# Transformer block: group norm, deformable attention, GEGLU, self-attention and mixture of experts

A Trainium2 kernel in raw Bass, and a series of changes to it. Each change is traced through the code, then its result is given.

The kernel processes 1024 tokens of 128 channels as 8 tiles of 128. It runs group norm and an input projection, deformable sampling attention over 8 heads, a GEGLU layer, self-attention with 8 heads, and a mixture of 16 experts. Each engine has its own instruction stream in one block, and counted semaphores with explicit `wait_ge` calls are the only order between engines. The tensor engine writes the eight banks of `ps`; the scalar and vector engines empty them, and GpSimd builds constants and hat-shaped interpolation weights in SBUF. Many buffers serve more than one purpose, for example `prod` lies on `hat_y` and `prob_t` on `wk3`, and credits such as `HOT_CREDIT` let the pipelined loops start.

## The inputs

The reference program's inputs, by name, type and shape:

~~~text
x: float32 [4, 128, 16, 16]
L0_conv_gn_g: float32 [128]
L0_conv_gn_b: float32 [128]
L0_conv_pin_w: float32 [128, 128]
L0_conv_pin_b: float32 [128]
L0_conv_ln1_g: float32 [128]
L0_conv_ln1_b: float32 [128]
L0_conv_vproj_w: float32 [128, 128]
L0_conv_vproj_b: float32 [128]
L0_conv_mvp_w: float32 [128, 128]
L0_conv_mvp_b: float32 [128]
L0_conv_soff_w: float32 [128, 128]
L0_conv_soff_b: float32 [128]
L0_conv_attw_w: float32 [128, 64]
L0_conv_attw_b: float32 [64]
L0_conv_mop_w: float32 [128, 128]
L0_conv_mop_b: float32 [128]
L0_conv_dout_w: float32 [128, 128]
L0_conv_dout_b: float32 [128]
L0_conv_ln3_g: float32 [128]
L0_conv_ln3_b: float32 [128]
L0_conv_geglu_w: float32 [128, 1024]
L0_conv_geglu_b: float32 [1024]
L0_conv_dense_w: float32 [512, 128]
L0_conv_dense_b: float32 [128]
L0_conv_pout_w: float32 [128, 128]
L0_conv_pout_b: float32 [128]
L1_attn_wq: float32 [128, 128]
L1_attn_wk: float32 [128, 128]
L1_attn_wv: float32 [128, 128]
L1_attn_wproj: float32 [128, 128]
L1_ffn_gate_weight: float32 [16, 128]
L1_ffn_w1: float32 [16, 512, 128]
L1_ffn_w2: float32 [16, 128, 512]
~~~

## The kernel

This version passes the check below. Parts that the changes do not touch are left out, as marked.

~~~python
from contextlib import ExitStack
import concourse.bass as bass
from concourse import mybir
ALU = mybir.AluOpType
ACT = mybir.ActivationFunctionType
AX_X = mybir.AxisListType.X
F32 = mybir.dt.float32
BF16 = mybir.dt.bfloat16
F32R = mybir.dt.float32r
U32 = mybir.dt.uint32
I32 = mybir.dt.int32
P = 128
B, C, HW = 4, 128, 256
T = B * HW
TILES = T // P
HALF = T // 2
NH, DH, NP = 8, 16, 8
HP = NH * NP
GROUPS = 8
NK = 3
PARTS = 3
AH, AD = 8, 16
HROWS = 64
SPLIT = 3 * AD
PAIRS = AH // 2
E, TOPK, F = 16, 2, 512
FT = F // P
GE = 4
EPS = 1e-5
ROUND = 1.5 * 2 ** 23
def columns(**widths):
    at, where = 0, {}
    for name, n in widths.items():
        where[name] = (at, at + n)
        at += n
    return where, at
WAT, WTOTAL = columns(pin=C, vprojT=C, mvp=C, mopT=C, dout=C, soff=2 * HP, attw=HP,
                      geglu=2 * GE * P, denseT=GE * P, pout=C, wq=AH * HROWS, wk=AH * HROWS, wv=C, wproj=C, gate=E)
VAT, VTOTAL = columns(gn_g=1, gn_b=1, ln1_g=1, ln1_b=1, vproj_b=1, mop_b=1,
                      ln3_g=1, ln3_b=1, geglu_b=2 * GE, dense_b=1)
RAT, RTOTAL = columns(mvp_b=C, soff_b=2 * HP, attw_b=HP, pin_b=C, dout_b=C, pout_b=C)
def build(nc, x, weights, vectors, rows, w1_t, w2_t, out):
    with ExitStack() as ctx:
        def sb(name, shape, dt=F32):
            return ctx.enter_context(nc.sbuf_tensor(name, shape, dt))
        def sem(name):
            return ctx.enter_context(nc.semaphore(name))
        ps = ctx.enter_context(nc.psum_tensor("ps", [P, 8, 512], F32))
# ... lines 49 to 78 left out
        def W(name):
            a, b = WAT[name]
            return w_sb[:, a:b]
        def V(name, j=0):
            a, _ = VAT[name]
            return v_sb[:, a + j:a + j + 1]
        def R(name):
            a, b = RAT[name]
            return r_sb[:, a:b]
        def tok(name):
            return sb(name, [P, TILES, C])
# ... lines 90 to 147 left out
        val_r = arena[:, at_r:at_r + n_val].rearrange("r (b h k d) -> r b h k d", b=B, h=NH, k=NK)
        prod = hat_y[:, :, :, :].rearrange("q k t r -> q (k t r)").rearrange(
            "q (s b n d) -> q s b n d", s=2, b=2, d=DH)
        msda = sb("msda", [P, TILES, NH, DH])
# ... lines 152 to 158 left out
        nmax_t = sb("nmax_t", [AH, 2, HW], F32R)
        prob_t = wk3[:, :, :, :].rearrange("q t n k -> q (t n k)")[:, 0:2 * 2 * HW].rearrange(
            "k (s c) -> k s c", s=2)
        o_raw = proj[:, :, :].rearrange("q t n -> q (t n)")[:, 0:2 * HW]
        inv_sum = sb("inv_sum", [P, 2, AH])
        o_tok = msda
# ... lines 165 to 184 left out
        z2_l = t0_k[:, :, :].rearrange("c t k -> c (t k)")
        silu_junk = y_half[:, :, :].bitcast(BF16).rearrange("f a b -> f (a b)")
        h_sum = sb("h_sum", [P, E, FT])
        h_mean = sb("h_mean", [P, 2, FT])
        h_col = sb("h_col", [P, 2, FT, E])
        y_mean = sb("y_mean", [E, P])
        def sems(names):
            return [sem(n) for n in names.split()]
        ld_x = [sem(f"ld_x{b}") for b in range(B)]
        ld_v, ld_r, ld_wa, ld_wb, ld_wc, ld_w2 = sems("ld_v ld_r ld_wa ld_wb ld_wc ld_w2")
        ld_w1 = sems("ld_w1_even ld_w1_odd")
        stored, pool_step, dve_step, consts, sel_ready, dve_consts = sems(
            "stored pool_step dve_step consts sel_ready dve_consts")
        bias_ready, = sems("bias_ready")
        gn_moments, gn_grouped, gn_varied, gn_stded, xn_ready = sems(
            "gn_moments gn_grouped gn_varied gn_stded xn_ready")
        pin_mm, t0_ready, fuse_mm, fuse_ready = sems("pin_mm t0_ready fuse_mm fuse_ready")
        lns = {n: {k: sem(f"{n}_{k}") for k in ("var", "std", "rstd", "norm", "turned", "out")}
               for n in ("ln1", "ln3", "lna", "lnf")}
        proj_mm, proj_ready, val_mm, val_ready, val_p0, val_r1, val_p1 = sems(
            "proj_mm proj_ready val_mm val_ready val_p0 val_r1 val_p1")
        y_halved, pair_ready, sq_ready, logit_sub, logit_exp, x_sided, hat_x_ready, rest_ready, y_sided, hat_y_ready = sems(
            "y_halved pair_ready sq_ready logit_sub logit_exp x_sided hat_x_ready rest_ready y_sided hat_y_ready")
        terms_ready, terms_mm, terms_t_ready, wk3_ready = sems("terms_ready terms_mm terms_t_ready wk3_ready")
        dist_mm, hot_ready, g_ready, g_free, prod_free = sems("dist_mm hot_ready g_ready g_free prod_free")
        msda_mm, msda_c_ready, out_mm, t1_ready, t1_mm, t1_c_ready = sems(
            "msda_mm msda_c_ready out_mm t1_ready t1_mm t1_c_ready")
        gate_mm, lin_mm, gelu_ready, ff_ready, x1_mm, x1_ready = sems(
            "gate_mm lin_mm gelu_ready ff_ready x1_mm x1_ready")
        qk_mm, high_ready, qk_ready, v_mm, v_ready, v_zeroed, v_placed = sems(
            "qk_mm high_ready qk_ready v_mm v_ready v_zeroed v_placed")
        sc_mm, nmax_ready, nt_mm, nmax_t_ready, st_mm, prob_ready, pv_mm = sems(
            "sc_mm nmax_ready nt_mm nmax_t_ready st_mm prob_ready pv_mm")
        o_raw_ready, turn_mm = sems("o_raw_ready turn_mm")
        inv_ready, o_ready, ot_mm, o_c_ready, ap_mm, x2_ready, x2_mm, x2_c_ready = sems(
            "inv_ready o_ready ot_mm o_c_ready ap_mm x2_ready x2_mm x2_c_ready")
        lg_mm, gap_ready, e2_ready, route_ready, rt_mm, route_t_ready, cnt_mm = sems(
            "lg_mm gap_ready e2_ready route_ready rt_mm route_t_ready cnt_mm")
        z2_parted, w1h_ready, w1_parted, mb_mm, xm_ready, h_mm, h_used = sems(
            "z2_parted w1h_ready w1_parted mb_mm xm_ready h_mm h_used")
        hmean_ready, hcol_ready, y_mm, y_ready, moe_mm, y_out_ready = sems(
            "hmean_ready hcol_ready y_mm y_ready moe_mm y_out_ready")
        def half(t, h):
            return t[:, h * HALF:(h + 1) * HALF]
        def four(t, h):
            return t[:, 4 * h:4 * h + 4, :].rearrange("k t c -> k (t c)")
        def rows4(t):
            return t.unsqueeze(1).to_broadcast([P, 4, P])
        def proj_ps(h):
            return ps[:, 4 * h:4 * h + 2, :].rearrange("k a (t n) -> k (a t) n", t=2)[:, :, 0:3 * HP]
        def val_ps(b):
            return ps[:, (6, 7, 2, 3)[b], 0:NK * C]
        def psum4(bank):
            return ps[:, bank, :].rearrange("k (t c) -> k t c", t=4)
        HOT_CREDIT, G_CREDIT, FREE_CREDIT, H_CREDIT, Y_CREDIT, O_CREDIT = 2, 3, 2, 2 * FT, 2, 1
        block = ctx.enter_context(nc.Block())
        @block.sync
        def _(sp):
            a, b1 = WAT["mvp"][1], WAT["attw"][1]
            for b in range(B):
                sp.dma_start(x_sb[:, b * HW:(b + 1) * HW], x[b]).then_inc(ld_x[b], 16)
            sp.dma_start(v_sb[:, :], vectors).then_inc(ld_v, 16)
            sp.dma_start(w_sb[:, 0:a], weights[:, 0:a]).then_inc(ld_wa, 16)
            sp.dma_start(r_sb[:, :], rows.to_broadcast([P, RTOTAL])).then_inc(ld_r, 16)
            sp.dma_start(w_sb[:, a:b1], weights[:, a:b1]).then_inc(ld_wb, 16)
            sp.dma_start(w_sb[:, b1:], weights[:, b1:]).then_inc(ld_wc, 16)
            for n in range(2):
                sp.dma_start(w1_sb[:, n, :], w1_t[n]).then_inc(ld_w1[n], 16)
            sp.wait_ge(g_ready, 4 * NH + G_CREDIT)
            sp.dma_start(w2_sb, w2_t).then_inc(ld_w2, 16)
            with sp.Fori(0, E // 2 - 1) as i:
                for n in range(2):
                    sp.wait_ge(w1_parted, 2 * i + n + 1)
                    sp.dma_start(w1_sb[:, n, :], w1_t[bass.ds(2 * i + 2 + n, 1)].rearrange("e d f -> (e d) f")).then_inc(
                        ld_w1[n], 16)
            for h in range(2):
                sp.wait_ge(y_out_ready, h + 1)
                sp.dma_start(out[2 * h:2 * h + 2].rearrange("b c l -> c b l"),
                             half(y_out, h).rearrange("c (b l) -> c b l", b=2)).then_inc(stored, 16)
            sp.wait_ge(stored, 32)
        @block.gpsimd
        def _(pool):
            nc.gpsimd.memset(one_c[:, :], 1.0)
            nc.gpsimd.memset(ident[:, :], 0.0).then_inc(pool_step, 1)
            nc.gpsimd.memset(group_mean[:, :], GROUPS / C).then_inc(pool_step, 1)
            pool.wait_ge(pool_step, 2)
            gm = group_mean[:, :].rearrange("c (g i) -> c g i", g=GROUPS)
            per = C // GROUPS
            nc.gpsimd.affine_select(out=gm, in_=gm, compare_op=ALU.is_ge, fill=0.0, base=0,
                                    pattern=[[-per, GROUPS], [0, per]], channel_multiplier=1).then_inc(pool_step, 1)
            pool.wait_ge(pool_step, 3)
            nc.gpsimd.affine_select(out=gm, in_=gm, compare_op=ALU.is_ge, fill=0.0, base=per - 1,
                                    pattern=[[per, GROUPS], [0, per]], channel_multiplier=-1).then_inc(consts, 1)
            nc.gpsimd.affine_select(out=ident[:, :], in_=ident[:, :], compare_op=ALU.not_equal, fill=1.0,
                                    base=0, pattern=[[-1, P]], channel_multiplier=1).then_inc(consts, 1)
            nc.gpsimd.iota(row_i[:, :], pattern=[[0, 1]], base=0, channel_multiplier=1).then_inc(consts, 1)
            nc.gpsimd.iota(expert_i[:, :], pattern=[[1, E]], base=0, channel_multiplier=0).then_inc(consts, 1)
            nc.gpsimd.iota(own_i[:, :, :], pattern=[[1, E], [-1, E]], base=0, channel_multiplier=0).then_inc(consts, 1)
            nc.gpsimd.memset(terms[:, :, :, :, :], 0.0).then_inc(consts, 1)
            nc.gpsimd.affine_select(out=ident_less[:, :], in_=one_c[:, 0:1].to_broadcast([P, P]), compare_op=ALU.is_equal,
                                    fill=0.0, base=0, pattern=[[-1, P]], channel_multiplier=1).then_inc(pool_step, 1)
            pool.wait_ge(pool_step, 4)
            nc.gpsimd.memset(ident_less[:, P - 1:P], 0.0).then_inc(consts, 1)
            s3 = sel[:, :, :, :].rearrange("k h p j -> k (h p) j")
            nc.gpsimd.iota(s3, pattern=[[0, 4 * NP], [-2, P]], base=0, channel_multiplier=0,
                           allow_small_or_imprecise_dtypes=True).then_inc(sel_ready, 1)
            for k, (op, fill) in enumerate([(ALU.is_equal, 0.0), (ALU.not_equal, 1.0), (ALU.not_equal, 1.0)]):
                pool.wait_ge(sel_ready, k + 1)
                nc.gpsimd.affine_select(out=sel[:, :, :, :], in_=sel[:, :, :, :], compare_op=op, fill=fill, base=-NP * k,
                                        pattern=[[-32, 4], [-1, NP], [0, P]], channel_multiplier=1).then_inc(sel_ready, 1)
            def hat(out, at, k, spare, sided, ready, n):
                nc.gpsimd.tensor_scalar(out, at, 1.0 - k, 1.0, ALU.add, ALU.min)
                nc.gpsimd.tensor_scalar(spare, at, float(-k), 0.0, ALU.add, ALU.max).then_inc(sided, 1)
                pool.wait_ge(sided, n + 1)
                nc.gpsimd.tensor_tensor(out, out, spare, ALU.subtract).then_inc(ready, 1)
            pool.wait_ge(proj_ready, 4)
            hat(hat_x[:, :, :], proj[:, :, 0:HP], 0, hat_y[:, 0, :, :], x_sided, hat_x_ready, 0)
            pool.wait_ge(hat_x_ready, 1)
            pool.wait_ge(rest_ready, 1)
            for k in range(NK):
                hat(hat_y[:, k, :, :], y_rest[:, :, :], k, hat_y[:, k + 1, :, :] if k + 1 < NK else y_half[:, :, :],
                    y_sided, hat_y_ready, k)
                pool.wait_ge(hat_y_ready, k + 1)
            pool.wait_ge(x1_mm, TILES)
            for slot in range(2):
                nc.gpsimd.memset(v_wide[:, slot, :, :, :], 0.0).then_inc(v_zeroed, 1)
                pool.wait_ge(v_zeroed, slot + 1)
                for i in range(4):
                    nc.gpsimd.memset(v_wide[:, slot, :, i::4, 32 * i + AD:32 * i + AD + 1], 1.0)
            def place_values(b, slot):
                for i in range(4):
                    ins = nc.gpsimd.tensor_tensor(
                        v_wide[:, slot, :, i::4, 32 * i:32 * i + AD],
                        v_k[:, bass.ds(2 * b, 2), :].rearrange("k t (h d) -> k t h d", h=AH)[:, :, i::4, :],
                        one_c[:, 0:1].unsqueeze(2).unsqueeze(3).to_broadcast([P, 2, 2, AD]), ALU.mult)
                ins.then_inc(v_placed, 1)
            pool.wait_ge(v_ready, 2)
            place_values(0, 0)
            place_values(1, 1)
            with pool.Fori(1, B // 2) as i:
                for n in range(2):
                    pool.wait_ge(pv_mm, 2 * AH * i + AH * n - AH + FREE_CREDIT)
                    place_values(2 * i + n, n)
            nc.gpsimd.memset(chosen_b[:, :, :], 0.0).then_inc(pool_step, 1)
            for h in range(2):
                pool.wait_ge(lns["lnf"]["out"], h + 1)
                nc.gpsimd.tensor_copy(half(z2_h, h).bitcast(F32R), half(z2, h)).then_inc(z2_parted, 1)
            for h in range(2):
                pool.wait_ge(z2_parted, h + 1)
                nc.gpsimd.tensor_tensor(half(z2_l, h), half(z2, h), half(z2_h, h), ALU.subtract).then_inc(z2_parted, 1)
            with pool.Fori(0, E // 2) as i:
                for n in range(2):
                    pool.wait_ge(ld_w1[n], 16 * i + 16)
                    pool.wait_ge(h_mm, 2 * FT * i + FT * n + FT)
                    nc.gpsimd.tensor_tensor(w1_h[:, n, :], w1_sb[:, n, :],
                                            one_c[:, 0:1].to_broadcast([P, F]), ALU.mult).then_inc(w1h_ready, 1)
                    pool.wait_ge(w1h_ready, 2 * i + n + 1)
                    nc.gpsimd.tensor_tensor(w1_l[:, n, :], w1_sb[:, n, :], w1_h[:, n, :].bitcast(F32),
                                            ALU.subtract).then_inc(w1_parted, 1)
        CONSTS = 7
        VALUE_ORDER = (2, 3, 0, 1)
        @block.scalar
        def _(act):
            def ln_std_of(s, halves=(0, 1)):
                for h in halves:
                    act.wait_ge(s["var"], h + 1)
                    nc.scalar.activation(ln_std[:, 4 * h:4 * h + 4], ln_mv[:, 4 * h:4 * h + 4, 1], ACT.Sqrt,
                                         bias=eps_c[:, 0:1]).then_inc(s["std"], 1)
            def ln_out(s, bank, dst, gain=1.0, bias=0.0):
                for h in range(2):
                    act.wait_ge(s["turned"], 4 * (h + 1))
                    nc.scalar.activation(half(dst, h), ps[:, bank + h, :], ACT.Identity,
                                         scale=gain, bias=bias).then_inc(s["out"], 1)
            act.wait_ge(dve_consts, 1)
            act.wait_ge(gn_varied, 1)
            nc.scalar.activation(gn_std[:, :], gn_var[:, :], ACT.Sqrt, bias=eps_c[:, 0:1]).then_inc(gn_stded, 1)
            for h in range(2):
                ln_std_of(lns["ln1"], (h,))
                nc.scalar.activation(four(t0_k, h), ps[:, h, :], ACT.Copy).then_inc(t0_ready, 1)
            act.wait_ge(fuse_mm, 1)
            nc.scalar.activation(fused[:, :, :].rearrange("c n k -> c (n k)"), ps[:, 4, :], ACT.Copy).then_inc(fuse_ready, 1)
            act.wait_ge(fuse_mm, 2)
            nc.scalar.activation(w_dp[:, :, :].rearrange("c n k -> c (n k)"), ps[:, 5, :], ACT.Copy).then_inc(fuse_ready, 1)
            nc.scalar.activation(b_dp[:, :], ps[:, 6, 0:P], ACT.Copy).then_inc(fuse_ready, 1)
            act.wait_ge(ld_v, 16)
            ln_out(lns["ln1"], 2, q_c, V("ln1_g"), V("ln1_b"))
            for h in range(2):
                act.wait_ge(y_halved, h + 1)
                for j in range(2):
                    t = 4 * h + 2 * j
                    nc.scalar.activation(proj[:, t:t + 2, :], proj_ps(h)[:, 2 * j:2 * j + 2, :], ACT.Copy).then_inc(
                        proj_ready, 1)
            act.wait_ge(pair_ready, 1)
            nc.scalar.activation(pair_sq[:, :, :], pair[:, :, :], ACT.Square).then_inc(sq_ready, 1)
            def value_rows(s, b):
                return s[:, b, :, :, :].rearrange("r h k d -> r k h d")
            def first_part(n, b):
                act.wait_ge(val_mm, n + 1)
                nc.scalar.activation(value_rows(val_p[0], b), val_ps(b).rearrange("r (k h d) -> r k h d", k=NK, h=NH),
                                     ACT.Copy).then_inc(val_p0, 1)
            for n, b in enumerate(VALUE_ORDER[:3]):
                first_part(n, b)
            for g in range(2):
                act.wait_ge(terms_mm, TILES * (g + 1))
                nc.scalar.activation(terms_t[:, g, :], ps[:, g, :].bitcast(BF16), ACT.Copy).then_inc(terms_t_ready, 1)
            first_part(3, VALUE_ORDER[3])
            def one_hots(i, u, which=range(NP // 2)):
                act.wait_ge(g_ready, 4 * i + 2 * u + 1)
                for c in which:
                    act.wait_ge(dist_mm, 8 * i + 4 * u + c + 1)
                    nc.scalar.activation(hot[:, u, 2 * c:2 * c + 2, :, :],
                                         ps[:, 2 * (c % 2):2 * (c % 2) + 2, :].rearrange("r p (b q) -> r p b q", b=B),
                                         ACT.Relu, scale=-1.0, bias=one_less_sq[:, 0:1]).then_inc(hot_ready, 1)
            one_hots(0, 0, range(0, 2))
            act.wait_ge(val_r1, B)
            nc.scalar.activation(val_p[1], val_r, ACT.Copy).then_inc(val_p1, 1)
            one_hots(0, 0, range(2, 4))
            act.wait_ge(logit_sub, 1)
            nc.scalar.activation(aw[:, :, :], aw[:, :, :], ACT.Exp).then_inc(logit_exp, 1)
            with act.Fori(0, NH - 1) as i:
                one_hots(i, 1)
                one_hots(i + 1, 0)
            one_hots(NH - 1, 1)
            for h in range(2):
                act.wait_ge(msda_mm, 4 * (h + 1))
                nc.scalar.activation(half(msda_c, h), ps[:, h, :], ACT.Copy).then_inc(msda_c_ready, 1)
            ln_std_of(lns["ln3"])
            ln_out(lns["ln3"], 4, hn, V("ln3_g"), V("ln3_b"))
            n = 0
            for j in range(GE):
                for h in range(2):
                    act.wait_ge(gate_mm, n + 1)
                    if n >= 2:
                        act.wait_ge(ff_ready, n - 1)
                    nc.scalar.activation(gelu_g[:, n % 2, :], ps[:, n % 2, :], ACT.Gelu,
                                         bias=V("geglu_b", GE + j)).then_inc(gelu_ready, 1)
                    n += 1
            for h in range(2):
                act.wait_ge(t1_mm, 4 * (h + 1))
                nc.scalar.activation(half(t1_c, h), ps[:, 6 + h, :], ACT.Copy).then_inc(t1_c_ready, 1)
            ln_std_of(lns["lna"])
            ln_out(lns["lna"], 6, z1)
            def high_parts(b, slot, n):
                act.wait_ge(qk_mm, 4 * b + n + 1)
                q_or_k, pairs = n // 2, slice(2 * (n % 2), 2 * (n % 2) + 2)
                nc.scalar.activation(qkp[q_or_k][:, slot, pairs, :],
                                     ps[:, 6 + n % 2, :].rearrange("c (n t) -> c n t", n=2), ACT.Identity,
                                     scale=high_by[:, q_or_k:q_or_k + 1]).then_inc(high_ready, 1)
            def exp_scores(b, h):
                act.wait_ge(st_mm, AH * b + h + 1)
                act.wait_ge(pv_mm, AH * b + h + 1)
                nc.scalar.activation(prob_t[:, h % 2, :], ps[:, 2 + h % 2, :], ACT.Exp).then_inc(prob_ready, 1)
            def attend(b, slot, last):
                for h in range(AH):
                    exp_scores(b, h)
                    if h in (0, 1) and not last:
                        for n in (2 * h, 2 * h + 1):
                            high_parts(b + 1, 1 - slot, n)
                act.wait_ge(pv_mm, AH * b + AH + FREE_CREDIT)
                nc.scalar.activation(o_raw, ps[:, 4, :], ACT.Copy).then_inc(o_raw_ready, 1)
# ... lines 445 to 455 left out
            for h in range(2):
                act.wait_ge(ot_mm, 4 * (h + 1))
                nc.scalar.activation(half(o_c, h), ps[:, 4 + h, :], ACT.Copy).then_inc(o_c_ready, 1)
            ln_std_of(lns["lnf"])
            ln_out(lns["lnf"], 2, z2)
            for h in range(2):
                act.wait_ge(x2_mm, 4 * (h + 1))
# ... lines 463 to 475 left out
        def _(dve):
            count = [0]
            def link(ins):
                count[0] += 1
                ins.then_inc(dve_step, 1)
                dve.wait_ge(dve_step, count[0])
            def ln_stats(s, src, h):
                for t in range(4 * h, 4 * h + 4):
                    ins = nc.vector.bn_stats(ln_st[:, t, :], src[:, t, :])
                link(ins)
                for t in range(4 * h, 4 * h + 4):
                    ins = nc.vector.bn_aggr(ln_mv[:, t, :], ln_st[:, t, :])
                ins.then_inc(s["var"], 1)
            def ln_apply(s, src):
                for h in range(2):
                    dve.wait_ge(s["std"], h + 1)
                    nc.vector.reciprocal(ln_rstd[:, 4 * h:4 * h + 4], ln_std[:, 4 * h:4 * h + 4]).then_inc(s["rstd"], 1)
                    dve.wait_ge(s["rstd"], h + 1)
                    dve.wait_ge(s["var"], h + 1)
                    for t in range(4 * h, 4 * h + 4):
                        nc.vector.tensor_scalar(nrm[:, t, :], src[:, t, :], ln_mv[:, t, 0:1], ln_rstd[:, t:t + 1],
                                                ALU.subtract, ALU.mult).then_inc(s["norm"], 1)
# ... lines 498 to 509 left out
            link(nc.vector.tensor_tensor(gn_sq[:, :], gn_mv[:, :, 0], gn_mv[:, :, 0], ALU.mult))
            nc.vector.tensor_tensor(gn_mv[:, :, 1], gn_mv[:, :, 1], gn_sq[:, :], ALU.add).then_inc(gn_moments, 1)
            dve.wait_ge(gn_grouped, 1)
            link(nc.vector.tensor_copy(gn_g[:, :, :], ps[:, 7, 0:2 * B].rearrange("c (b m) -> c b m", b=B)))
# ... lines 514 to 525 left out
            for b in range(B):
                cols = slice(b * HW, (b + 1) * HW)
                nc.vector.tensor_scalar(xn[:, cols], x_sb[:, cols], gn_scale[:, b:b + 1], gn_shift[:, b:b + 1],
                                        ALU.mult, ALU.add).then_inc(xn_ready, 1)
            dve.wait_ge(consts, CONSTS)
            nc.vector.tensor_copy(ident_b[:, :], ident[:, :])
# ... lines 532 to 534 left out
            link(nc.vector.tensor_tensor(one_less_sq[:, :], row_f[:, :], row_f[:, :], ALU.mult))
            nc.vector.tensor_scalar(one_less_sq[:, :], one_less_sq[:, :], -1.0, 1.0, ALU.mult, ALU.add)
            link(nc.vector.tensor_reduce(row_groups[:, :, :], ident[:, :].rearrange("p (u g i) -> p u g i", u=2, g=4),
                                         AX_X, ALU.add))
            link(nc.vector.tensor_tensor(row_group[:, :], row_groups[:, 0, :], row_groups[:, 1, :], ALU.add))
            for n, scale in enumerate((AD ** -0.5, 1.0)):
                low = row_group[:, n + 1:n + 2]
                nc.vector.tensor_scalar(raw_by[:, n:n + 1], low, scale, None, ALU.mult)
                nc.vector.tensor_scalar(high_by[:, n:n + 1], low, -2.0 * scale, scale, ALU.mult, ALU.add)
            nc.vector.tensor_copy(pick[:, :], ident[0:AH, 0:AH]).then_inc(dve_consts, 1)
            nc.vector.memset(gap[:, 0:1], 0.0).then_inc(hot_ready, HOT_CREDIT)
# ... lines 546 to 548 left out
            for h in range(2):
                dve.wait_ge(pin_mm, 4 * (h + 1))
                ln_stats(lns["ln1"], ps[:, 0:2, :].rearrange("k a (t c) -> k (a t) c", c=C), h)
            dve.wait_ge(t0_ready, 2)
            ln_apply(lns["ln1"], t0_k)
            for h in range(2):
                tiles = slice(4 * h, 4 * h + 4)
                dve.wait_ge(proj_mm, 4 * (h + 1))
                nc.vector.tensor_scalar(y_half[:, tiles, :], proj_ps(h)[:, :, HP:2 * HP], 0.5, (HW - 3) / 4,
                                        ALU.mult, ALU.add).then_inc(y_halved, 1)
            dve.wait_ge(y_halved, 2)
            link(nc.vector.tensor_scalar(y_half[:, :, :], y_half[:, :, :], 0.0, float(HW // 2 - 1), ALU.max, ALU.min))
            nc.vector.tensor_scalar(pair[:, :, :], y_half[:, :, :], ROUND, -ROUND, ALU.add, ALU.add).then_inc(pair_ready, 1)
            def by_head(t):
                return t[:, :, :].rearrange("q t (h p) -> q t h p", p=NP)
            dve.wait_ge(pair_ready, 1)
            link(nc.vector.tensor_tensor(terms[:, :, :, 1, :], by_head(pair), by_head(pair), ALU.mult))
            nc.vector.tensor_copy(terms[:, :, :, 0, :], by_head(pair))
            dve.wait_ge(sq_ready, 1)
            nc.vector.tensor_tensor(terms[:, :, :, 2, :], by_head(pair_sq), terms[:, :, :, 1, :],
                                    ALU.subtract).then_inc(terms_ready, 1)
            dve.wait_ge(proj_ready, 4)
            link(nc.vector.tensor_scalar(y_pos[:, :, :], proj[:, :, HP:2 * HP], 1.0, (HW - 1) / 2, ALU.mult, ALU.add))
            nc.vector.scalar_tensor_tensor(out=y_rest[:, :, :], in0=pair[:, :, :], scalar=-2.0, in1=y_pos[:, :, :],
                                           op0=ALU.mult, op1=ALU.add).then_inc(rest_ready, 1)
            for n, b in enumerate(VALUE_ORDER):
                dve.wait_ge(val_p0, n + 1)
                nc.vector.tensor_tensor(val_r[:, b, :, :, :].rearrange("r h k d -> r k h d"),
                                        val_ps(b).rearrange("r (k h d) -> r k h d", k=NK, h=NH),
                                        val_p[0][:, b, :, :, :].rearrange("r h k d -> r k h d"),
                                        ALU.subtract).then_inc(val_r1, 1)
            logits = proj[:, :, 2 * HP:].rearrange("q t (h p) -> q t h p", p=NP)
            l3 = lmax[:, :].rearrange("q (t h) -> q t h", h=NH)
            a4 = aw[:, :, :].rearrange("q (t h) p -> q t h p", h=NH)
            link(nc.vector.tensor_reduce(l3, logits, AX_X, ALU.max))
            nc.vector.tensor_tensor(a4, logits, l3.unsqueeze(3).to_broadcast([P, TILES, NH, NP]),
                                    ALU.subtract).then_inc(logit_sub, 1)
            dve.wait_ge(val_p1, 1)
            nc.vector.tensor_tensor(val_p[2], val_r, val_p[1], ALU.subtract).then_inc(val_p1, 1)
            dve.wait_ge(logit_exp, 1)
            link(nc.vector.tensor_reduce(lsum[:, :], aw[:, :, :], AX_X, ALU.add))
            link(nc.vector.reciprocal(lsum[:, :], lsum[:, :]))
            link(nc.vector.tensor_tensor(aw[:, :, :], aw[:, :, :],
                                         lsum[:, :].unsqueeze(2).to_broadcast([P, TILES * NH, NP]), ALU.mult))
            dve.wait_ge(hat_x_ready, 1)
            flat = aw[:, :, :].rearrange("q (t h) p -> q t (h p)", h=NH)
            link(nc.vector.scalar_tensor_tensor(out=hat_x[:, :, :], in0=hat_x[:, :, :], scalar=0.0, in1=flat,
                                                op0=ALU.max, op1=ALU.mult))
            for k in range(NK):
                dve.wait_ge(hat_y_ready, k + 1)
                nc.vector.scalar_tensor_tensor(out=wk3[:, :, :, k], in0=hat_y[:, k, :, :], scalar=0.0, in1=hat_x[:, :, :],
                                               op0=ALU.max, op1=ALU.mult).then_inc(wk3_ready, 1)
            dve.wait_ge(wk3_ready, NK)
            with dve.Fori(0, NH) as i:
                for u in range(2):
                    for c in range(2):
                        dve.wait_ge(g_ready, 4 * i + 2 * u + c + 1 + G_CREDIT)
                        dve.wait_ge(prod_free, 4 * i + 2 * u + c + 1)
                        g = ps[:, 4 + 2 * c:6 + 2 * c, 0:NP * NK * DH].rearrange("q b (n d) -> q b n d", d=DH)
                        w = wk3[:, 4 * c + u:4 * c + u + 3:2, bass.ds(i * NP, NP), :].rearrange("q b p k -> q b (p k)")
                        nc.vector.tensor_tensor(prod[:, c, :, :, :], g,
                                                w.unsqueeze(3).to_broadcast([P, 2, NP * NK, DH]),
                                                ALU.mult).then_inc(g_free, 1)
                    for c in range(2):
                        dve.wait_ge(g_free, 4 * i + 2 * u + c + 1 + FREE_CREDIT)
                        nc.vector.tensor_reduce(msda[:, 4 * c + u:4 * c + u + 3:2, bass.ds(i, 1), :].rearrange(
                                                    "q b h d -> q b (h d)"),
                                                prod[:, c, :, :, :].rearrange("q b n d -> q b d n"),
                                                AX_X, ALU.add).then_inc(prod_free, 1)
            for h in range(2):
                nc.vector.tensor_tensor(t0_k[:, 4 * h:4 * h + 4, :], t0_k[:, 4 * h:4 * h + 4, :], rows4(b_out),
                                        ALU.add).then_inc(t0_ready, 1)
            for h in range(2):
                dve.wait_ge(out_mm, 4 * (h + 1))
                dve.wait_ge(t0_ready, 3 + h)
                nc.vector.tensor_tensor(t1_k[:, 4 * h:4 * h + 4, :], psum4(2 + h), t0_k[:, 4 * h:4 * h + 4, :],
                                        ALU.add).then_inc(t1_ready, 1)
                dve.wait_ge(t1_ready, h + 1)
                ln_stats(lns["ln3"], t1_k, h)
            ln_apply(lns["ln3"], t1_k)
            n = 0
            for j in range(GE):
                for h in range(2):
                    dve.wait_ge(gelu_ready, n + 1)
                    dve.wait_ge(lin_mm, n + 1)
                    nc.vector.scalar_tensor_tensor(out=half(ff[:, j, :], h), in0=ps[:, 2 + n % 2, :],
                                                   scalar=V("geglu_b", j), in1=gelu_g[:, n % 2, :],
                                                   op0=ALU.add, op1=ALU.mult).then_inc(ff_ready, 1)
                    n += 1
            for h in range(2):
                dve.wait_ge(x1_mm, 4 * (h + 1))
                nc.vector.tensor_tensor(x1_k[:, 4 * h:4 * h + 4, :], psum4(4 + h), rows4(b_dp[:, :]), ALU.add).then_inc(x1_ready, 1)
                dve.wait_ge(x1_ready, h + 1)
                ln_stats(lns["lna"], x1_k, h)
            ln_apply(lns["lna"], x1_k)
            nc.vector.memset(gap[:, 4:5], 0.0).then_inc(prob_ready, FREE_CREDIT)
            nc.vector.memset(gap[:, 5:6], 0.0).then_inc(pv_mm, FREE_CREDIT)
            nc.vector.memset(gap[:, 6:7], 0.0).then_inc(o_raw_ready, O_CREDIT)
            nc.vector.memset(gap[:, 7:8], 0.0).then_inc(o_ready, O_CREDIT)
            def parts(b, slot, n):
                dve.wait_ge(high_ready, 4 * b + n + 1)
                q_or_k, pairs = n // 2, slice(2 * (n % 2), 2 * (n % 2) + 2)
                to = qkp[q_or_k][:, slot, pairs, :]
                nc.vector.scalar_tensor_tensor(out=to, in0=ps[:, 6 + n % 2, :].rearrange("c (n t) -> c n t", n=2),
                                               scalar=raw_by[:, q_or_k:q_or_k + 1], in1=to.bitcast(F32),
                                               op0=ALU.mult, op1=ALU.add).then_inc(qk_ready, 1)
            def row_max(b, h):
                dve.wait_ge(sc_mm, AH * b + h + 1)
                nc.vector.tensor_reduce(nmax[:, :, h], ps[:, h % 2, :].rearrange("q (t k) -> q t k", t=2),
                                        AX_X, ALU.max, negate=True).then_inc(nmax_ready, 1)
            def max_rows(b, slot):
                dve.wait_ge(nt_mm, b + 1)
                nc.vector.tensor_copy(nmax_t[:, slot, :], ps[0:AH, 0, 0:HW]).then_inc(nmax_t_ready, 1)
# ... lines 662 to 686 left out
            for h in range(2):
                dve.wait_ge(ap_mm, 4 * (h + 1))
                nc.vector.tensor_tensor(x2_k[:, 4 * h:4 * h + 4, :], psum4(h), x1_k[:, 4 * h:4 * h + 4, :],
                                        ALU.add).then_inc(x2_ready, 1)
                dve.wait_ge(x2_ready, h + 1)
                ln_stats(lns["lnf"], x2_k, h)
# ... lines 693 to 714 left out
            def masked(e, n):
                dve.wait_ge(h_mm, FT * e + FT)
                for h in range(2):
                    dve.wait_ge(mb_mm, 2 * e + h + 1)
                    nc.vector.tensor_tensor(half(xm_h[:, n, :], h), half(z2_h, h), ps[:, h, :], ALU.mult)
                    nc.vector.tensor_tensor(half(xm_l[:, n, :], h), half(z2_l, h), ps[:, h, :],
                                            ALU.mult).then_inc(xm_ready, 1)
# ... lines 722 to 730 left out
            def expert_pair(i, first, last):
                masked(2 * i + 1, 1)
                if not first:
                    means(2 * i - 1, 1)
                if not last:
                    masked(2 * i + 2, 0)
                means(2 * i, 0)
# ... lines 738 to 744 left out
            link(nc.vector.tensor_tensor(oh2[:, :, :], oh2[:, :, :],
                                         rw2[:, :].unsqueeze(2).to_broadcast([P, TILES, E]), ALU.mult))
            nc.vector.tensor_tensor(route[:, :, :], oh1[:, :, :], oh2[:, :, :], ALU.add).then_inc(route_ready, 1)
            dve.wait_ge(cnt_mm, 1)
            link(nc.vector.tensor_scalar(cnt[:, :], ps[:, 7, 0:E], float(P), 1.0, ALU.mult, ALU.max))
# ... lines 750 to 759 left out
            for h in range(2):
                dve.wait_ge(moe_mm, h + 1)
                dve.wait_ge(x2_c_ready, h + 1)
                nc.vector.tensor_tensor(half(y_out, h), half(x2_c, h), ps[:, 2 + h, :], ALU.add).then_inc(y_out_ready, 1)
        @block.tensor
        def _(pe):
            def turn(s, bank):
                for t in range(TILES):
                    pe.wait_ge(s["norm"], t + 1)
                    nc.tensor.transpose(ps[:, bank + t // 4, P * (t % 4):P * (t % 4) + P], nrm[:, t, :],
                                        ident[:, :]).then_inc(s["turned"], 1)
            def tile_of(bank, t):
                return ps[:, bank + t // 4, P * (t % 4):P * (t % 4) + P]
# ... lines 773 to 790 left out
            for t in range(TILES):
                pe.wait_ge(xn_ready, t // 2 + 1)
                nc.tensor.matmul(tile_of(0, t), xn[:, t * P:(t + 1) * P], W("pin"), start=False, stop=True,
                                 skip_group_check=True).then_inc(pin_mm, 1)
            pe.wait_ge(ld_wc, 16)
            for j in range(GE):
# ... lines 797 to 801 left out
            def proj_bias(h):
                for j in range(2):
                    nc.tensor.matmul(proj_ps(h)[:, 2 * j:2 * j + 2, :], ident[:, :], r_proj, start=True, stop=False,
                                     skip_group_check=True)
            pe.wait_ge(t0_ready, 2)
            pe.wait_ge(lns["ln1"]["var"], 2)
            proj_bias(0)
            turn(lns["ln1"], 2)
            pe.wait_ge(fuse_ready, 2)
            proj_bias(1)
            for t in range(TILES):
                pe.wait_ge(lns["ln1"]["out"], t // (TILES // 2) + 1)
                nc.tensor.matmul(proj_ps(t // 4)[:, t % 4, :], q_c[:, t * P:(t + 1) * P], soff_attw,
                                 start=False, stop=True, skip_group_check=True).then_inc(proj_mm, 1)
            def values(b):
                o = val_ps(b).rearrange("r (k c) -> r k c", k=NK)
# ... lines 818 to 842 left out
            def distances(i, u, c):
                pe.wait_ge(hot_ready, 8 * i + 4 * u + c + 1)
                for p in (2 * c, 2 * c + 1):
                    ins = nc.tensor.matmul(ps[:, 2 * (c % 2) + p % 2, :],
                                           sel[:, bass.ds(i % 4, 1), p, :].rearrange("k h j -> k (h j)"),
                                           terms_t[:, bass.ds(i // 4, 1), u * HALF:(u + 1) * HALF].rearrange(
                                               "k g q -> k (g q)"))
                ins.then_inc(dist_mm, 1)
# ... lines 851 to 862 left out
            def sample(i, last):
                for c in range(NP // 2):
                    distances(i, 1, c)
                    gather(i, 0, c)
                for c in range(NP // 2):
                    if not last:
                        distances(i + 1, 0, c)
                    gather(i, 1, c)
# ... lines 871 to 890 left out
            for t in range(TILES):
                pe.wait_ge(t1_ready, t // 4 + 1)
                nc.tensor.transpose(tile_of(6, t), t1_k[:, t, :], ident[:, :]).then_inc(t1_mm, 1)
            turn(lns["ln3"], 4)
            n = 0
            geglu = W("geglu")
            for j in range(GE):
                for h in range(2):
                    pe.wait_ge(lns["ln3"]["out"], h + 1)
                    if n >= 2:
                        pe.wait_ge(gelu_ready, n - 1)
# ... lines 902 to 925 left out
            def head(slot, q_or_k, h):
                r = HROWS * (h % 2)
                return qkp[q_or_k][r:r + SPLIT, slot, h // 2, :]
# ... lines 929 to 939 left out
            def turn_max(b):
                pe.wait_ge(nmax_ready, AH * b + AH)
                for t in range(2):
                    ins = nc.tensor.transpose(ps[0:AH, 0, t * P:(t + 1) * P], nmax[:, t, :], ident[:, :])
                ins.then_inc(nt_mm, 1)
# ... lines 945 to 972 left out
            def attend(b, slot, last):
# ... lines 974 to 988 left out
                turn_out(b)
            pe.wait_ge(lns["lna"]["out"], 2)
            for n in range(4):
                project(0, n)
# ... lines 993 to 1017 left out
            for t in range(TILES):
                pe.wait_ge(lns["lnf"]["out"], t // 4 + 1)
                ins = nc.tensor.matmul(ps[:, 4, t * E:(t + 1) * E], z2[:, t * P:(t + 1) * P], W("gate"))
            ins.then_inc(lg_mm, 1)
# ... lines 1022 to 1031 left out
            def choose(e):
                for h in range(2):
                    if not (isinstance(e, int) and e == 0):
                        pe.wait_ge(xm_ready, 2 * e + h - 1)
                    nc.tensor.matmul(ps[:, h, :], ident_b[:, bass.ds(e, 1)].to_broadcast([P, P]),
                                     half(chosen_t, h)).then_inc(mb_mm, 1)
# ... lines 1038 to 1050 left out
            def mean_out(e, n):
                pe.wait_ge(hcol_ready, e + 1)
                for f in range(FT):
                    ins = nc.tensor.matmul(ps[0:E, 6, 0:P], h_col[:, n, f, :],
                                           w2_sb[:, bass.ds(FT * e + f, 1), :].rearrange("f n d -> f (n d)"),
                                           start=False, stop=False, skip_group_check=True)
                ins.then_inc(y_mm, 1)
# ... lines 1058 to 1086 left out
def kernel(**inputs):
# ... lines 1088 to 1091 left out
    def L(n):
        return a["L0_conv_" + n]
    def thrice(w):
        heads = w.T.reshape(C, AH, AD)
        return np.concatenate([heads] * 3 + [np.zeros_like(heads)], axis=2).reshape(C, AH * HROWS)
# ... lines 1097 to 1115 left out
    for name, v in arrays.items():
        v = np.ascontiguousarray(v)
        feeds[f"in_{name}"] = v
        args.append(nc.dram_tensor(f"in_{name}", v.shape, F32, kind="ExternalInput").ap())
    out = nc.dram_tensor("out", (B, C, HW), F32, kind="ExternalOutput").ap()
# ... lines 1121 to 1124 left out
~~~

## The check

Each version is built for the chip and then run in the instruction-level simulator with its race detector on. The run must end, and the outputs must be finite and agree with the reference within bounds. A version can fail by a data race (a PSUM bank conflict among them), a semaphore race, a deadlock, NaN or inf, wrong values, a read of memory that it has not written, or a refusal by the build. The simulator fills memory that was never written with NaN and refuses most reads of bytes that still belong to an earlier tile.

## Change 1, to the kernel above

~~~diff
--- before.py
+++ after.py
@@ -345,8 +345,8 @@
         VALUE_ORDER = (2, 3, 0, 1)
         @block.scalar
         def _(act):
-            def ln_std_of(s, halves=(0, 1)):
-                for h in halves:
+            def ln_std_of(s):
+                for h in range(2):
                     act.wait_ge(s["var"], h + 1)
                     nc.scalar.activation(ln_std[:, 4 * h:4 * h + 4], ln_mv[:, 4 * h:4 * h + 4, 1], ACT.Sqrt,
                                          bias=eps_c[:, 0:1]).then_inc(s["std"], 1)
@@ -359,8 +359,9 @@
             act.wait_ge(gn_varied, 1)
             nc.scalar.activation(gn_std[:, :], gn_var[:, :], ACT.Sqrt, bias=eps_c[:, 0:1]).then_inc(gn_stded, 1)
             for h in range(2):
-                ln_std_of(lns["ln1"], (h,))
+                act.wait_ge(pin_mm, 4 * (h + 1))
                 nc.scalar.activation(four(t0_k, h), ps[:, h, :], ACT.Copy).then_inc(t0_ready, 1)
+            ln_std_of(lns["ln1"])
             act.wait_ge(fuse_mm, 1)
             nc.scalar.activation(fused[:, :, :].rearrange("c n k -> c (n k)"), ps[:, 4, :], ACT.Copy).then_inc(fuse_ready, 1)
             act.wait_ge(fuse_mm, 2)
@@ -369,7 +370,7 @@
             act.wait_ge(ld_v, 16)
             ln_out(lns["ln1"], 2, q_c, V("ln1_g"), V("ln1_b"))
             for h in range(2):
-                act.wait_ge(y_halved, h + 1)
+                act.wait_ge(proj_mm, 4 * (h + 1))
                 for j in range(2):
                     t = 4 * h + 2 * j
                     nc.scalar.activation(proj[:, t:t + 2, :], proj_ps(h)[:, 2 * j:2 * j + 2, :], ACT.Copy).then_inc(
~~~

The scalar engine's copies into `t0_k` and `proj` now wait on `pin_mm` and `proj_mm` instead of the vector engine's statistics and `y_halved`, and `ln_std_of` runs after both `t0_k` copies. Two things are to be checked: whether the scalar and vector engines' reads of the same `ps` banks may overlap in time, and whether every later write to those banks follows both engines' reads.

When `pin_mm` reaches 4, the vector engine runs `ln_stats` for h = 0. Its four `bn_stats` read tiles 0 to 3, 128 columns each, which are the 512 columns of bank 0 on all 128 partitions. The scalar copy into `four(t0_k, h)` now starts on the same count of 4 and reads `ps[:, 0, :]`, the same bank. The wait that would put it behind the statistics, on `s["var"]`, sits in `ln_std_of`, which now follows both copies. Nothing orders the two reads. The Trainium skill's page on PSUM states that two engines on one bank and quadrant collide, reads against reads included, and that colliding reads return wrong data.

The next printed write to banks 0 and 1 is `proj_bias(0)`, behind `pe.wait_ge(t0_ready, 2)` and `pe.wait_ge(lns["ln1"]["var"], 2)`, so it follows both engines' reads.

The `proj` copies repeat the fault: they and the `y_half` `tensor_scalar` both wait for `proj_mm` at `4 * (h + 1)` and read `proj_ps(h)`. Those matmuls come after `t0_ready` is 2, so bank 0 under `t0_k` is met first.

Verdict: it fails with a data race.

Result: the version failed with a data race.

~~~text
PsumBankConflict: PSUM bank conflict (core 0): Activation READ(ps) and the earlier DVE READ(ps) both use PSUM bank 0, partitions 0-31, and nothing orders them: the earlier instruction is DVE instruction #51 and engine Activation is only synchronized with DVE instructions through #28. Two engines may not access one 2048-byte PSUM bank within the same 32-partition quadrant at the same time, reads included and whether or not their bytes overlap (here partitions 0-127 on DVE and 0-127 on Activation): the bank is one single-ported RAM per partition and the hardware does not arbitrate. On trn2 the NEFF runs to completion and NRT reports TRAINIUM_NC_ERROR_TYPE_PSUM_COLLISION (NRT_EXEC_COMPLETED_WITH_ERR, code 1004), a colliding read can return corrupted data and a colliding Activation or DVE write is mostly dropped; measured for every pairing of a PE write, an Activation read or write and a DVE read or write in one block, clean across quadrants and across banks. Order the two with a semaphore wait, or put them on different banks. (neuron-cc's scheduler fences such pairs, in a pass concourse does not run; Tile serializes the accesses to each PSUM bank.)
[cut]
~~~

## Change 2, to the kernel above

~~~diff
--- before.py
+++ after.py
@@ -203,8 +203,8 @@
                for n in ("ln1", "ln3", "lna", "lnf")}
         proj_mm, proj_ready, val_mm, val_ready, val_p0, val_r1, val_p1 = sems(
             "proj_mm proj_ready val_mm val_ready val_p0 val_r1 val_p1")
-        y_halved, pair_ready, sq_ready, logit_sub, logit_exp, x_sided, hat_x_ready, rest_ready, y_sided, hat_y_ready = sems(
-            "y_halved pair_ready sq_ready logit_sub logit_exp x_sided hat_x_ready rest_ready y_sided hat_y_ready")
+        y_halved, pair_ready, sq_ready, logit_sub, logit_exp, x_sided, hat_x_ready, rest_ready, y_sided, y_abs, hat_y_ready, hat_y2_ready = sems(
+            "y_halved pair_ready sq_ready logit_sub logit_exp x_sided hat_x_ready rest_ready y_sided y_abs hat_y_ready hat_y2_ready")
         terms_ready, terms_mm, terms_t_ready, wk3_ready = sems("terms_ready terms_mm terms_t_ready wk3_ready")
         dist_mm, hot_ready, g_ready, g_free, prod_free = sems("dist_mm hot_ready g_ready g_free prod_free")
         msda_mm, msda_c_ready, out_mm, t1_ready, t1_mm, t1_c_ready = sems(
@@ -292,19 +292,17 @@
                 pool.wait_ge(sel_ready, k + 1)
                 nc.gpsimd.affine_select(out=sel[:, :, :, :], in_=sel[:, :, :, :], compare_op=op, fill=fill, base=-NP * k,
                                         pattern=[[-32, 4], [-1, NP], [0, P]], channel_multiplier=1).then_inc(sel_ready, 1)
-            def hat(out, at, k, spare, sided, ready, n):
+            def hat(out, at, k, spare, sided, ready):
                 nc.gpsimd.tensor_scalar(out, at, 1.0 - k, 1.0, ALU.add, ALU.min)
                 nc.gpsimd.tensor_scalar(spare, at, float(-k), 0.0, ALU.add, ALU.max).then_inc(sided, 1)
-                pool.wait_ge(sided, n + 1)
+                pool.wait_ge(sided, 1)
                 nc.gpsimd.tensor_tensor(out, out, spare, ALU.subtract).then_inc(ready, 1)
+            spare = wk3[:, :, :, :].rearrange("q t n k -> q (t n k)")[:, 0:TILES * HP].rearrange("q (t n) -> q t n", n=HP)
             pool.wait_ge(proj_ready, 4)
-            hat(hat_x[:, :, :], proj[:, :, 0:HP], 0, hat_y[:, 0, :, :], x_sided, hat_x_ready, 0)
+            hat(hat_x[:, :, :], proj[:, :, 0:HP], 0, spare, x_sided, hat_x_ready)
             pool.wait_ge(hat_x_ready, 1)
             pool.wait_ge(rest_ready, 1)
-            for k in range(NK):
-                hat(hat_y[:, k, :, :], y_rest[:, :, :], k, hat_y[:, k + 1, :, :] if k + 1 < NK else y_half[:, :, :],
-                    y_sided, hat_y_ready, k)
-                pool.wait_ge(hat_y_ready, k + 1)
+            hat(hat_y[:, 2, :, :], y_rest[:, :, :], 2, spare, y_sided, hat_y2_ready)
             pool.wait_ge(x1_mm, TILES)
             for slot in range(2):
                 nc.gpsimd.memset(v_wide[:, slot, :, :, :], 0.0).then_inc(v_zeroed, 1)
@@ -395,12 +393,16 @@
                     nc.scalar.activation(hot[:, u, 2 * c:2 * c + 2, :, :],
                                          ps[:, 2 * (c % 2):2 * (c % 2) + 2, :].rearrange("r p (b q) -> r p b q", b=B),
                                          ACT.Relu, scale=-1.0, bias=one_less_sq[:, 0:1]).then_inc(hot_ready, 1)
-            one_hots(0, 0, range(0, 2))
             act.wait_ge(val_r1, B)
             nc.scalar.activation(val_p[1], val_r, ACT.Copy).then_inc(val_p1, 1)
-            one_hots(0, 0, range(2, 4))
+            act.wait_ge(rest_ready, 1)
+            for k in range(2):
+                nc.scalar.activation(hat_y[:, k, :, :], y_rest[:, :, :], ACT.Abs,
+                                     bias=shift_c[:, k:k + 1]).then_inc(y_abs, 1)
+            one_hots(0, 0, range(0, 1))
             act.wait_ge(logit_sub, 1)
             nc.scalar.activation(aw[:, :, :], aw[:, :, :], ACT.Exp).then_inc(logit_exp, 1)
+            one_hots(0, 0, range(1, 4))
             with act.Fori(0, NH - 1) as i:
                 one_hots(i, 1)
                 one_hots(i + 1, 0)
@@ -585,6 +587,10 @@
                                     ALU.subtract).then_inc(logit_sub, 1)
             dve.wait_ge(val_p1, 1)
             nc.vector.tensor_tensor(val_p[2], val_r, val_p[1], ALU.subtract).then_inc(val_p1, 1)
+            for k in range(2):
+                dve.wait_ge(y_abs, k + 1)
+                nc.vector.tensor_scalar(hat_y[:, k, :, :], hat_y[:, k, :, :], -1.0, 1.0, ALU.mult, ALU.add).then_inc(
+                    hat_y_ready, 1)
             dve.wait_ge(logit_exp, 1)
             link(nc.vector.tensor_reduce(lsum[:, :], aw[:, :, :], AX_X, ALU.add))
             link(nc.vector.reciprocal(lsum[:, :], lsum[:, :]))
@@ -595,7 +601,10 @@
             link(nc.vector.scalar_tensor_tensor(out=hat_x[:, :, :], in0=hat_x[:, :, :], scalar=0.0, in1=flat,
                                                 op0=ALU.max, op1=ALU.mult))
             for k in range(NK):
-                dve.wait_ge(hat_y_ready, k + 1)
+                if k < 2:
+                    dve.wait_ge(hat_y_ready, k + 1)
+                else:
+                    dve.wait_ge(hat_y2_ready, 1)
                 nc.vector.scalar_tensor_tensor(out=wk3[:, :, :, k], in0=hat_y[:, k, :, :], scalar=0.0, in1=hat_x[:, :, :],
                                                op0=ALU.max, op1=ALU.mult).then_inc(wk3_ready, 1)
             dve.wait_ge(wk3_ready, NK)
~~~

Slots 0 and 1 of `hat_y` move from GpSimd to a scalar `Abs` plus a vector `tensor_scalar`, GpSimd's scratch becomes part of `wk3`, and the first `one_hots` calls are reordered. Two things are to be checked: whether the reordered waits of scalar, vector and tensor engines form no cycle, and whether GpSimd's last use of `spare` precedes the vector engine's first write to `wk3`.

The scalar copy of `val_r` needs `val_r1` at 4, which the vector engine raises behind `val_p0` from earlier scalar copies. `Abs` needs `rest_ready`, raised before those subtractions. `one_hots(0, 0, range(0, 1))` needs `dist_mm` at 1; `distances` waits there for `hot_ready` at 1, inside the credit of 2, and the kernel above asked for that count even earlier in the scalar stream. `Exp` needs `logit_sub`, which precedes the vector waits on `val_p1`, `y_abs` and `logit_exp`. No wait closes a circle.

`spare` is the first 8 * 64 = 512 of the 1536 columns of `wk3`. GpSimd's second `hat` call fills it, and its `subtract` reads it before raising `hat_y2_ready`. The vector engine's product for k = 0 writes columns 0, 3, 6 and so on, 171 of them inside `spare`.

Before that write it has waited for `hat_x_ready` at 1, which covers only the first `hat` call, and `hat_y_ready` at 1, which its own `tensor_scalar` raises. `dve.wait_ge(hat_y2_ready, 1)` stands only at k = 2. The write into `wk3` can land while GpSimd's `subtract` still reads there.

Verdict: it fails with a data race.

Result: the version failed with a data race.

~~~text
RaceCondition: Single-core race (core 0)
WRITE(wk3) without proper synchronization with prior op READ(wk3) which is Pool instruction #27, but this WRITE is only synchronized with Pool instructions through #24.
Prior Instruction I-137 :  PL TensorTensor wait:S[y_sided]>=1 out=[dt.float32@hat_y_set+1024:[[1536, 128], [1, 512]]] in=[dt.float32@hat_y_set+1024:[[1536, 128], [1, 512]], dt.float32@wk3_set:[[1536, 128], [1, 512]]] op=AluOpType.subtract  update:S[hat_y2_ready]++1
[cut]
~~~

## Change 3, to the kernel above

This one passes the check and is taken as given; later changes start from it.

~~~diff
--- before.py
+++ after.py
@@ -203,8 +203,8 @@
                for n in ("ln1", "ln3", "lna", "lnf")}
         proj_mm, proj_ready, val_mm, val_ready, val_p0, val_r1, val_p1 = sems(
             "proj_mm proj_ready val_mm val_ready val_p0 val_r1 val_p1")
-        y_halved, pair_ready, sq_ready, logit_sub, logit_exp, x_sided, hat_x_ready, rest_ready, y_sided, hat_y_ready = sems(
-            "y_halved pair_ready sq_ready logit_sub logit_exp x_sided hat_x_ready rest_ready y_sided hat_y_ready")
+        y_halved, pair_ready, sq_ready, logit_sub, logit_exp, x_sided, hat_x_ready, rest_ready, y_sided, y_abs, hat_y_ready, hat_y2_ready = sems(
+            "y_halved pair_ready sq_ready logit_sub logit_exp x_sided hat_x_ready rest_ready y_sided y_abs hat_y_ready hat_y2_ready")
         terms_ready, terms_mm, terms_t_ready, wk3_ready = sems("terms_ready terms_mm terms_t_ready wk3_ready")
         dist_mm, hot_ready, g_ready, g_free, prod_free = sems("dist_mm hot_ready g_ready g_free prod_free")
         msda_mm, msda_c_ready, out_mm, t1_ready, t1_mm, t1_c_ready = sems(
~~~

## Change 4, on top of change 3

~~~diff
--- before.py
+++ after.py
@@ -292,19 +292,16 @@
                 pool.wait_ge(sel_ready, k + 1)
                 nc.gpsimd.affine_select(out=sel[:, :, :, :], in_=sel[:, :, :, :], compare_op=op, fill=fill, base=-NP * k,
                                         pattern=[[-32, 4], [-1, NP], [0, P]], channel_multiplier=1).then_inc(sel_ready, 1)
-            def hat(out, at, k, spare, sided, ready, n):
+            def hat(out, at, k, spare, sided, ready):
                 nc.gpsimd.tensor_scalar(out, at, 1.0 - k, 1.0, ALU.add, ALU.min)
                 nc.gpsimd.tensor_scalar(spare, at, float(-k), 0.0, ALU.add, ALU.max).then_inc(sided, 1)
-                pool.wait_ge(sided, n + 1)
+                pool.wait_ge(sided, 1)
                 nc.gpsimd.tensor_tensor(out, out, spare, ALU.subtract).then_inc(ready, 1)
             pool.wait_ge(proj_ready, 4)
-            hat(hat_x[:, :, :], proj[:, :, 0:HP], 0, hat_y[:, 0, :, :], x_sided, hat_x_ready, 0)
+            hat(hat_x[:, :, :], proj[:, :, 0:HP], 0, y_half[:, :, :], x_sided, hat_x_ready)
             pool.wait_ge(hat_x_ready, 1)
             pool.wait_ge(rest_ready, 1)
-            for k in range(NK):
-                hat(hat_y[:, k, :, :], y_rest[:, :, :], k, hat_y[:, k + 1, :, :] if k + 1 < NK else y_half[:, :, :],
-                    y_sided, hat_y_ready, k)
-                pool.wait_ge(hat_y_ready, k + 1)
+            hat(hat_y[:, 2, :, :], y_rest[:, :, :], 2, y_half[:, :, :], y_sided, hat_y2_ready)
             pool.wait_ge(x1_mm, TILES)
             for slot in range(2):
                 nc.gpsimd.memset(v_wide[:, slot, :, :, :], 0.0).then_inc(v_zeroed, 1)
@@ -395,12 +392,16 @@
                     nc.scalar.activation(hot[:, u, 2 * c:2 * c + 2, :, :],
                                          ps[:, 2 * (c % 2):2 * (c % 2) + 2, :].rearrange("r p (b q) -> r p b q", b=B),
                                          ACT.Relu, scale=-1.0, bias=one_less_sq[:, 0:1]).then_inc(hot_ready, 1)
-            one_hots(0, 0, range(0, 2))
             act.wait_ge(val_r1, B)
             nc.scalar.activation(val_p[1], val_r, ACT.Copy).then_inc(val_p1, 1)
-            one_hots(0, 0, range(2, 4))
+            act.wait_ge(rest_ready, 1)
+            for k in range(2):
+                nc.scalar.activation(hat_y[:, k, :, :], y_rest[:, :, :], ACT.Abs,
+                                     bias=shift_c[:, k:k + 1]).then_inc(y_abs, 1)
+            one_hots(0, 0, range(0, 1))
             act.wait_ge(logit_sub, 1)
             nc.scalar.activation(aw[:, :, :], aw[:, :, :], ACT.Exp).then_inc(logit_exp, 1)
+            one_hots(0, 0, range(1, 4))
             with act.Fori(0, NH - 1) as i:
                 one_hots(i, 1)
                 one_hots(i + 1, 0)
@@ -585,6 +586,10 @@
                                     ALU.subtract).then_inc(logit_sub, 1)
             dve.wait_ge(val_p1, 1)
             nc.vector.tensor_tensor(val_p[2], val_r, val_p[1], ALU.subtract).then_inc(val_p1, 1)
+            for k in range(2):
+                dve.wait_ge(y_abs, k + 1)
+                nc.vector.tensor_scalar(hat_y[:, k, :, :], hat_y[:, k, :, :], -1.0, 1.0, ALU.mult, ALU.add).then_inc(
+                    hat_y_ready, 1)
             dve.wait_ge(logit_exp, 1)
             link(nc.vector.tensor_reduce(lsum[:, :], aw[:, :, :], AX_X, ALU.add))
             link(nc.vector.reciprocal(lsum[:, :], lsum[:, :]))
@@ -595,7 +600,10 @@
             link(nc.vector.scalar_tensor_tensor(out=hat_x[:, :, :], in0=hat_x[:, :, :], scalar=0.0, in1=flat,
                                                 op0=ALU.max, op1=ALU.mult))
             for k in range(NK):
-                dve.wait_ge(hat_y_ready, k + 1)
+                if k < 2:
+                    dve.wait_ge(hat_y_ready, k + 1)
+                else:
+                    dve.wait_ge(hat_y2_ready, 1)
                 nc.vector.scalar_tensor_tensor(out=wk3[:, :, :, k], in0=hat_y[:, k, :, :], scalar=0.0, in1=hat_x[:, :, :],
                                                op0=ALU.max, op1=ALU.mult).then_inc(wk3_ready, 1)
             dve.wait_ge(wk3_ready, NK)
~~~

Scalar and vector code takes over `hat_y` slots 0 and 1, GpSimd keeps `hat_x` and slot 2 with `y_half` as scratch for both, and early `one_hots` calls are reordered. Two things are to be checked: whether `shift_c` is written before `Abs` reads it and gives each slot its shift, and whether the vector engine has finished with `y_half` before GpSimd first writes it.

`Abs` with `bias=shift_c[:, k:k + 1]`, followed by the vector `tensor_scalar` with -1.0 and 1.0, gives 1 - |`y_rest` + shift|. GpSimd's old form, min(y + 1 - k, 1) - max(y - k, 0), equals 1 - |y - k|, so column k has to hold -k. The lines that write `shift_c` are not printed, and the second place decides without them.

The vector engine writes `y_half` in two halves and raises `y_halved` to 2. After `dve.wait_ge(y_halved, 2)` it clamps `y_half` in place, then reads it to form `pair` and raises `pair_ready`. The scalar copies into `proj` have `y_halved` as their latest wait on the vector engine, two copies for each half, and bring `proj_ready` to 4.

GpSimd's first `hat` call starts on `pool.wait_ge(proj_ready, 4)` and writes its scratch into `y_half`. That chain reaches back to `y_halved` at 2, ahead of both the clamp and the read for `pair`. `pool.wait_ge(rest_ready, 1)`, which does follow `pair`, comes only after this call and protects just the second use. GpSimd's write to `y_half` is therefore unordered with the vector engine's read, and `pair` can be formed from scratch values.

Verdict: it fails with a data race.

Result: the version failed with a data race.

~~~text
RaceCondition: Single-core race (core 0)
WRITE(y_half) without proper synchronization with prior op READ(y_half) which is DVE instruction #77, but this WRITE is only synchronized with DVE instructions through #75.
Prior Instruction I-781 : DVE TensorScalarPtr wait:S[dve_step]>=16 out=[dt.float32@pair_set:[[512, 128], [1, 512]]] in=[dt.float32@y_half_set:[[512, 128], [1, 512]], 12582912, -12582912] op0=AluOpType.add reverse0=False op1=AluOpType.add reverse1=False apply_transpose=False is_tensor_scalar_addr=False is_scalar_tensor_tensor=False is_tensor_tensor_scan=False negate_second_output=False  update:S[pair_ready]++1
[cut]
~~~
